# A change to a kernel

A Trainium2 kernel in raw Bass. Each change is traced through the code before it is run; then its result is given, and at the end why.

## The inputs

From the reference program:

~~~python
kernel_name = 'mk_gnn_resnorm_d4_gnn_r8_b416d5'
~~~

The reference program's inputs, by name, type and shape:

~~~text
x: float32 [6250, 48]
src: int32 [206250]
dst: int32 [206250]
edge_attr_40: float32 [206250, 40]
edge_weight: float32 [206250]
edge_weight1: float32 [206250, 1]
node_type_119: int32 [6250]
node_vec: float32 [6250]
L1_gnn_w_rel1: float32 [48, 48]
L1_gnn_w_root1: float32 [48, 48]
L1_gnn_b1: float32 [48]
L1_gnn_w_rel2: float32 [48, 48]
L1_gnn_w_root2: float32 [48, 48]
L1_gnn_b2: float32 [48]
L2_gnn_W1: float32 [48, 40]
L2_gnn_b1: float32 [48]
L2_gnn_W2: float32 [48, 48]
L2_gnn_b2: float32 [48]
L2_gnn_emb: float32 [119, 32]
L2_gnn_adaptW: float32 [32, 32]
L2_gnn_gamma: float32 [48]
L2_gnn_beta: float32 [48]
L3_gnn_W: float32 [48, 48]
L3_gnn_b: float32 [48]
~~~

## The kernel

This version passes the check below. Parts that the changes do not touch are left out, as marked.

~~~python
from contextlib import ExitStack
import concourse.bass as bass
from concourse import mybir
F32 = mybir.dt.float32
I32 = mybir.dt.int32
U32 = mybir.dt.uint32
BF16 = mybir.dt.bfloat16
F16 = mybir.dt.float16
ALU = mybir.AluOpType
ACT = mybir.ActivationFunctionType
AX = mybir.AxisListType
P = 128
H = 48
N = 6250
NT = -(-N // P)
NP = NT * P
HT = 13
LOOPS = 62
T = 2 * HT * LOOPS
EP = T * P
Q = 124
W = EP // Q
HE = HT * P
NEL = 119
G = 32
R = 40
CUTOFF = 6.0
EPS = 1e-5
BIG = 1e30
NTAB = 5
TROWS = NP + P
UW = H + 1 + G
DW = 10
DH = 64
# ... lines 35 to 39 left out
PADN = NP - 1
# ... lines 41 to 43 left out
PI = 3.141592653589793
def build(nc, x_n, dst_r, dst_c, src_c, src_f, e1_r, e1_c, ew_c, attr_t, z_f, nv_n,
          emb_t, emb, adapt_t, w_rel1, w_root1, b1, w_rel2, w_root2, b2,
          m_w1t, m_b1, m_w2t, m_b2, gamma, beta, w3, b3, out):
    xu_tab = nc.dram_tensor("xu_tab", [NP, UW], F32).ap()
    u_edges = nc.dram_tensor("u_edges", [2 * LOOPS, P, HT * G], F32).ap()
    adj = nc.dram_tensor("adj", [P, (NP + DH) * NT], BF16).ap()
    rel_f = nc.dram_tensor("rel_f", [Q, W], BF16).ap()
    sums = [nc.dram_tensor(f"sums{k}", [TROWS, H + 1], F32).ap() for k in range(NTAB)]
    max_tab = nc.dram_tensor("max_tab", [NP, 1], F32).ap()
    row_tab = nc.dram_tensor("row_tab", [NP, H], F32).ap()
    hmv_tab = nc.dram_tensor("hmv_tab", [NP, UW], F32).ap()
    hg_edges = nc.dram_tensor("hg_edges", [2 * LOOPS, P, HT * UW], F32).ap()
    with ExitStack() as ctx:
        def sb(name, shape, dt=F32):
            return ctx.enter_context(nc.sbuf_tensor(name, shape, dt))
        def sem(name):
            return ctx.enter_context(nc.semaphore(name))
        X = sb("X", [P, NT, H])
        HN = sb("HN", [P, NT, H])
        HMV = sb("HMV", [P, NT + 1, 3, UW], BF16)
        ACC = sb("ACC", [P, NT + 1, AW])
        rel_c = sb("rel_c", [P, T])
        ex_c = sb("ex_c", [P, T])
        cw_c = sb("cw_c", [P, T])
        src_i = sb("src_i", [P, T + 2 * HT], I32)
        hoff = sb("hoff", [1, Q], I32)
        coff = sb("coff", [1, Q], I32)
# ... lines 72 to 75 left out
        nv = sb("nv", [P, NT])
        iota_f = sb("iota_f", [P, 2 * P])
        iota_p = sb("iota_p", [P, 2])
# ... lines 79 to 92 left out
        gam = sb("gam", [P, H])
        bet = sb("bet", [P, H])
# ... lines 95 to 97 left out
        ev = sb("ev", [NEL, 2 * G])
        embt = sb("embt", [G, NEL])
        adt = sb("adt", [G, G])
        half_pi = sb("half_pi", [P, 1])
# ... lines 102 to 114 left out
        rel_r = sb("rel_r", [Q, W], BF16)
        bad = sb("bad", [P, 8])
        bad_1 = sb("bad_1", [P, 1])
        flag = sb("flag", [1, 1], I32)
        diff = sb("diff", [P, HT])[:, :]
        diff2 = sb("diff2", [P, HT])[:, :]
        ACC_flat = ACC[:, :, :].rearrange("p a b -> p (a b)")
        HMV_flat = HMV[:, :, :, :].rearrange("p a c b -> p (a c b)")
        WORK = 28270
        work = sb("work", [P, WORK])
        def carve(at, rows, *shape):
            n = 1
            for s in shape:
                n *= s
            assert at[0] + n <= WORK, (at[0] + n, WORK)
            v = work[0:rows, at[0]:at[0] + n]
            at[0] += n
            if len(shape) == 2:
                v = v.rearrange("p (a b) -> p a b", b=shape[1])
            if len(shape) == 3:
                v = v.rearrange("p (a b c) -> p a b c", b=shape[1], c=shape[2])
            return v
# ... lines 137 to 139 left out
        g_rows = carve(a, P, UW)
# ... lines 141 to 150 left out
        g_oh = carve(a, P, NP)
        g_hmv = carve([at_oh], P, NT, UW)
        a = [at_oh]
        g_dst_b = carve(a, P, W)
        g_e1_b = carve(a, P, W)
        g_pen = carve(a, P, W)
        ps = ctx.enter_context(nc.psum_tensor("ps", [P, 8 * 512], F32))
        a = [0]
        dr_i = carve(a, Q, W)
        dr_f = carve(a, Q, W)
        e1_s = carve(a, Q, W)
        rst_f = carve(a, Q, W)
        rst_b = carve(a, Q, W)
        mx_f = carve(a, Q, W)
        mx_b = carve(a, Q, W)
        v_rest = work[:, 0:NT * G].rearrange("p (a b) -> p a b", b=G)
        base_i = carve(a, P, T)
        dc_i = carve(a, P, T)
        tmp_c = ACC_flat[:, 0:T]
        ohz = carve(a, NEL, NP)
        z_b = ohz
        xu = carve([NT * G], P, NT, UW)
        prep_end = a[0]
        a = [0]
        a = [0]
        idx_st = carve(a, P, 2, HT)
        G_ring = carve(a, P, 2, HT, UW)
        G_parts = G_ring.bitcast(BF16)
# ... lines 179 to 198 left out
        hwin = [carve(a, P, 3 * UW).bitcast(BF16) for _ in range(2)]
        eq = [carve(a, P, HT, P // 2).bitcast(BF16) for _ in range(2)]
        s1t = [carve(a, 2 * H + 1, PC) for _ in range(2)]
        hg = [carve(a, P, HT, UW) for _ in range(2)]
        gate = [carve(a, P, HT, H) for _ in range(2)]
        u_s = [carve(a, P, HT, G) for _ in range(2)]
        uv = carve(a, P, HT, G)
# ... lines 206 to 210 left out
        first = carve(a, P, HT)
# ... lines 212 to 214 left out
        parts = carve(a, P, NT, 3 * H // 2).bitcast(BF16)
        cat = carve(a, P, NT, 2 * H + 1)
        cat_t = carve([a[0]], P, NT, P)
# ... lines 218 to 223 stand in the diff
        agg = carve(l_at, P, NT, H + 1)
        ld = [carve(l_at, P, NT, H + 1) for _ in range(2)]
        tc = cat[:, :, 0:H]
# ... lines 227 to 231 left out
        gw_step = sem("gw_step")
        edge_ends = sem("edge_ends")
# ... lines 234 to 239 stand in the diff
        rel_rows_made = sem("rel_rows_made")
        rel_stored = sem("rel_stored")
        zeros_made = sem("zeros_made")
        tabs_zeroed = sem("tabs_zeroed")
        ohz_made = sem("ohz_made")
        ev_mm = sem("ev_mm")
        ev_made = sem("ev_made")
        uv_mm = sem("uv_mm")
# ... lines 248 to 252 left out
        shifted = sem("shifted")
# ... lines 254 to 256 left out
        cos_arg = sem("cos_arg")
        cos_made = sem("cos_made")
# ... lines 259 to 261 left out
        win_taken = sem("win_taken")
        cleared = sem("cleared")
        carried = sem("carried")
        adj_stored = sem("adj_stored")
        store_turn = sem("store_turn")
        piece_done = sem("piece_done")
# ... lines 268 to 273 left out
        xu_made = sem("xu_made")
        xu_stored = sem("xu_stored")
# ... lines 276 to 291 left out
        dve_step = sem("dve_step")
# ... lines 293 to 348 left out
        def ps_run(bank, off, n, w):
            c = 512 * bank + off
            return ps[:, c:c + n * w].rearrange("p (a b) -> p a b", b=w)
# ... lines 352 to 355 left out
        pick_runs = [(0, 6, ps_run(5, 0, 6, UW)), (6, 6, ps_run(6, 0, 6, UW)), (12, 1, ps_run(2, 0, 1, UW))]
# ... lines 357 to 360 left out
        g_sums = ps[:, 0:NT * 64].rearrange("p (i c) -> p i c", c=64)
        part_sums = [ps[:, 1024 * h:1024 * (h + 1)].rearrange("p (w c) -> p w c", c=512) for h in range(2)]
        win_ps = [ps[:, 512 * (4 + j):512 * (4 + j) + WN] for j in range(4)]
        uv_ps = ps[:, 0:NT * 2 * G].rearrange("p (i c) -> p i c", c=2 * G)
        conv_ps = [ps[:, 512 * (3 + b):512 * (3 + b) + 10 * H].rearrange("p (a b) -> p a b", b=H) for b in range(5)]
        def read_flag(eng):
            eng.wait_ge(flag_made, 1)
            return eng.value_load(flag[0:1, 0:1], min_val=0, max_val=1)
        block = ctx.enter_context(nc.Block())
# ... lines 370 to 383 stand in the diff
                             (b1c[0:H, :], m_b1.unsqueeze(1)), (b1c[H:2 * H, :], m_b1.unsqueeze(1)),
# ... lines 385 to 392 stand in the diff
            sp.wait_ge(zeros_made, 1)
            for k in range(NTAB):
# ... lines 395 to 397 left out
            sp.wait_ge(xu_made, 1)
            sp.dma_start(xu_tab.rearrange("(i p) f -> p i f", p=P), xu).then_inc(xu_stored, 16)
            for k in range(TAIL):
                c = N * NT + k * 1024
                n = min(1024, (NP + DH) * NT - c)
                sp.dma_start(adj[:, c:c + n], zero[:, :].bitcast(BF16)[:, 0:n]).then_inc(adj_stored, 16)
            path = read_flag(sp)
            with sp.If(path < 1):
                sp.sem_inc(u_free[0], 1)
                sp.sem_inc(u_free[1], 1)
                with sp.Fori(0, LOOPS) as g:
                    for h in range(2):
                        sp.wait_ge(passes[0]["gathered"][h], (g + 1) * (16 * HT))
                        sp.dma_start(u_edges[bass.ds(g * 2 + h, 1)].rearrange("a p f -> (a p) f").rearrange("p (k f) -> p k f", f=G),
                                     G_ring[:, h, :, H + 1:UW]).then_inc(u_stored[h], 16)
# ... lines 413 to 415 left out
                        sp.wait_ge(piece_done, g * 2 + (h + 1))
# ... lines 417 to 419 left out
                        sp.dma_start(adj[:, bass.ds(c, DH * NT)], piece[h][:, 0:DH * NT]).then_inc(adj_stored, 16)
# ... lines 421 to 448 left out
            def general_rows(n, table, rows):
                sp.wait_ge(g_ready, n)
                sp.dma_start(table.rearrange("(i p) f -> p i f", p=P), rows).then_inc(g_tab, 16)
                sp.dma_start(g_dst_i.bitcast(I32), dst_c).then_inc(g_in, 16)
            with sp.If(path > 0):
                sp.wait_ge(g_ready, 1)
                sp.dma_start(g_dst_i.bitcast(I32), dst_c).then_inc(g_in, 16)
                sp.dma_start(g_e1, e1_c).then_inc(g_in, 16)
                with sp.Fori(0, Q) as q:
                    sp.wait_ge(g_seg_used, q + 1)
                    sp.sem_inc(store_turn, 1)
                    sp.dma_start(g_dst_b.bitcast(I32), dst_r[bass.ds(q, 1), :].to_broadcast([P, W])).then_inc(g_seg_in, 16)
                    sp.dma_start(g_e1_b, e1_r[bass.ds(q, 1), :].to_broadcast([P, W])).then_inc(g_seg_in, 16)
                sp.wait_ge(g_max_made, 1)
                with nc.allow_non_contiguous_dma(reason="one element per node, once"):
                    sp.dma_start(max_tab.rearrange("(i p) f -> p i f", p=P), g_max.unsqueeze(2)).then_inc(g_tab, 16)
# ... lines 465 to 471 left out
            def edge_loads(g, h):
# ... lines 473 to 476 left out
                sp.dma_start(attr_s[h][0:R, :], attr_t[:, bass.ds(n0, PC)]).then_inc(e_in[h], 16)
                sp.dma_start(attr_s[h][R:2 * R, :], attr_t[:, bass.ds(n0 + (HE - PC), PC)]).then_inc(e_in[h], 16)
                sp.dma_start(src_b[h].rearrange("p a b -> p (a b)").bitcast(I32),
                             src_f[bass.ds(n0, HE)].unsqueeze(0).to_broadcast([P, HE])).then_inc(e_in[h], 16)
                sp.dma_start(rel_b[h], rel_f.rearrange("q w -> (q w)")[bass.ds(n0, HE)].unsqueeze(0).to_broadcast([P, HE])).then_inc(e_in[h], 16)
            def u_loads(g, h):
# ... lines 483 to 485 left out
                sp.dma_start(u_s[h].rearrange("p a b -> p (a b)"),
                             u_edges[bass.ds(g * 2 + h, 1)].rearrange("a p f -> (a p) f")).then_inc(u_in[h], 16)
# ... lines 488 to 499 left out
            for k in range(NTAB):
                if k >= 2:
                    sp.wait_ge(sums_added, k - 1)
                sp.dma_start(ld[k % 2], sums[k][0:NP, :].rearrange("(i p) f -> p i f", p=P)).then_inc(sums_in[k % 2], 16)
# ... lines 504 to 510 left out
            sp.dma_start(out[0:full * P, :].rearrange("(i p) f -> p i f", p=P), X[:, 0:full, :]).then_inc(out_stored, 16)
            sp.dma_start(out[full * P:N, :], X[0:N - full * P, full, :]).then_inc(out_stored, 16)
            sp.wait_ge(out_stored, 32)
        @block.gpsimd
        def _(pool):
# ... lines 516 to 534 left out
            def general_gathers(m, table, width, tables):
                pool.wait_ge(g_tab, 16 * tables)
                with pool.Fori(0, T) as t:
                    pool.wait_ge(g_loops[m]["idx"], t + 1)
                    pool.sem_inc(pool_turn, 1)
                    pool.indirect_dma_start(g_rows[:, 0:width], None, table,
                                            bass.IndirectOffsetOnAxis(ap=g_idx_s.bitcast(U32), axis=0)).then_inc(g_loops[m]["row"], 16)
            def node_numbers(n):
                pool.wait_ge(g_ready, n)
                nc.gpsimd.iota(g_nodes.bitcast(I32), [[1, NP]], base=0, channel_multiplier=0).then_inc(g_iota, 1)
# ... lines 545 to 556 left out
            def scatter(g):
                for h in range(2):
                    pool.wait_ge(sidx_made[h], g + 1)
                    pool.wait_ge(smm_taken, g * 2 + h + 1)
                    for j in range(HT):
# ... lines 562 to 564 left out
                        pool.indirect_dma_start(sums[s % NTAB], bass.IndirectOffsetOnAxis(ap=sidx[h].bitcast(U32)[:, j:j + 1], axis=0),
# ... lines 566 to 573 left out
        def _(act):
# ... lines 575 to 577 left out
            def stage(k):
                pz = passes[k]
                def indices(g, h):
                    act.wait_ge(pz["used"][h], g + 1)
                    nc.scalar.copy(idx_st.bitcast(I32)[:, h, :], src_i[:, bass.ds(g * (2 * HT) + h * HT, HT)]).then_inc(pz["idx_ready"][h], 1)
                def columns(g, h):
                    wait(act, win_ready[h], g)
# ... lines 585 to 597 stand in the diff
                        if j == 8:
                            indices(g + h, 1 - h)
                            columns(g + 1, h)
                        c = act.value_load(toff[0:1, bass.ds(g * (2 * HT) + (h * HT + j), 1)], min_val=0, max_val=(DH - 1) * NT)
# ... lines 602 to 609 stand in the diff
                indices(0, 0)
                columns(0, 0)
                columns(0, 1)
# ... lines 613 to 618 stand in the diff
                    act.wait_ge(cat_turned, 13 * m + b + 1)
                    nc.scalar.copy(cat_t[0:K, 4 * b:4 * b + n, :].rearrange("p a b -> p (a b)"),
                                   ps[0:K, 512 * (b % 3):512 * (b % 3) + n * P]).then_inc(cat_taken, 1)
            act.wait_ge(rank_arg, 1)
# ... lines 623 to 630 stand in the diff
                stage(0)
            with act.If(path > 0):
                act.wait_ge(g_args, 1)
                nc.scalar.activation(ex_c[:, :], ex_c[:, :], ACT.Exp).then_inc(g_exps, 1)
# ... lines 635 to 640 stand in the diff
            act.wait_ge(s1_ones, 1)
            act.wait_ge(hmv_made, 1)
            def window(g, h):
                c = act.value_load(hcol[0:1, bass.ds(g * 2 + h, 1)], min_val=0, max_val=(NT - 1) * 3 * UW)
                nc.scalar.copy(hwin[h], HMV_flat[:, bass.ds(c, 6 * UW)]).then_inc(hwin_made[h], 1)
# ... lines 646 to 653 left out
            def third(g, general, first=False):
                for h in range(2):
                    wait(act, gate_mm[h], g)
                    for c in range(2):
                        act.wait_ge(z_mm, g * 4 + (2 * h + c + 1))
                        nc.scalar.activation(s1t[h][0:2 * H, c * CH:(c + 1) * CH], z_ps[c], ACT.Silu, bias=b1c[:, 0:1]).then_inc(silu_done, 1)
                    act.wait_ge(picked[h], g + 1)
                    wait(act, msg_made[h], g)
                    if general:
                        act.sem_inc(g_turn, 1)
                        nc.scalar.dma_start(hg[h].rearrange("p a b -> p (a b)"),
                                            hg_edges[bass.ds(g * 2 + h, 1)].rearrange("a p f -> (a p) f")).then_inc(g_hg_in, 16)
# ... lines 666 to 680 left out
                    elif not first:
                        take_sums(g - 1, 1)
            with act.If(path < 1):
                third(0, False, first=True)
                with act.Fori(1, LOOPS) as g:
                    third(g, False)
            with act.If(path > 0):
                third(0, True, first=True)
# ... lines 689 to 693 left out
            act.wait_ge(cat_made, 3)
            conv(2, H)
            sqrt_step(5)
# ... lines 697 to 703 stand in the diff
            for i in range(NT):
                ins = nc.tensor.matmul(uv_ps[:, i, :], ohz[:, i * P:(i + 1) * P], ev[:, :], start=True, stop=True)
            ins.then_inc(uv_mm, 1)
            pe.wait_ge(carry_out, 1)
            for c in range(4):
                ins = nc.tensor.transpose(ps[0:1, 7 * 512 + c * Q:7 * 512 + (c + 1) * Q], carry[:, c:c + 1], ident[0:Q, 0:Q])
            ins.then_inc(carry_rows, 1)
            pe.wait_ge(carry_scanned, 1)
            for c in range(2):
                ins = nc.tensor.transpose(ps[0:Q, 7 * 512 + 4 * Q + 4 * c:7 * 512 + 4 * Q + 4 * c + 1], cscan[0:1, c, :], ident[0:1, 0:1])
            nc.tensor.transpose(ps[0:1, 7 * 512:7 * 512 + P], bad_1[:, :], ident[:, :]).then_inc(carry_back, 1)
            pe.wait_ge(exp_made, 1)
            pe.wait_ge(uv_taken, 1)
            for b in range(HT):
                ins = nc.tensor.transpose(ps[:, b * P:b * P + Q], rst_b[:, b * P:(b + 1) * P], ident[0:Q, 0:Q])
            ins.then_inc(ex_turned, 1)
            def first_pass():
# ... lines 721 to 724 left out
                def window_products(g, h, j):
                    nc.tensor.matmul(win_ps[(h * HT + j) % 4], low_oh[h][:, j, :], win_oh[h][:, j, :], start=True, stop=False)
                    return pe.value_load(toff[0:1, bass.ds(g * (2 * HT) + (h * HT + j), 1)], min_val=0, max_val=(DH - 1) * NT)
                def windows(g, h, sums=None):
                    if sums:
                        pe.wait_ge(pz["oh_ready"][sums[1]], sums[0] + 1)
                        pe.wait_ge(pz["gathered"][sums[1]], (sums[0] + 1) * (16 * HT))
# ... lines 732 to 742 stand in the diff
                        if sums and 2 * j < HT:
                            tile_sums(sums[1], range(2 * j, min(2 * j + 2, HT)))
                def tile_sums(h, tiles):
# ... lines 746 to 778 left out
            def conv(m, source, K, rhs):
                pe.wait_ge(cat_made, m + 1)
                for b in range(13 + 1):
                    if b < 13:
                        if b >= 3:
                            pe.wait_ge(cat_taken, 13 * m + b - 2)
                        for i in range(4 * b, min(4 * b + 4, NT)):
                            c = 512 * (b % 3) + (i % 4) * P
                            ins = nc.tensor.transpose(ps[0:K, c:c + P], source[:, i, :], ident[:, :])
                        ins.then_inc(cat_turned, 1)
                    if b >= 1:
                        pe.wait_ge(cat_taken, 13 * m + b)
                        for i in range(4 * b - 4, min(4 * b, NT)):
                            ins = nc.tensor.matmul(conv_ps[i // 10][:, i % 10, :], cat_t[0:K, i, :], rhs, start=True, stop=True)
                ins.then_inc(conv_done, 1)
            path = read_flag(pe)
            def general_sums(m, rows, width):
                pe.wait_ge(g_ready, {G_FIRST: 2, 2: 3, 3: 4, 5: 6}[m])
                for b in range(7):
                    nc.tensor.matmul(ps[:, b * 512:(b + 1) * 512], zero[:, 0:P], zero[:, :], start=True, stop=False,
                                     skip_group_check=True)
                pe.sem_inc(g_loops[m]["mm"], 1)
                with pe.Fori(0, T) as t:
                    pe.wait_ge(g_loops[m]["row"], t * 16 + 16)
                    pe.wait_ge(g_loops[m]["oh"], t + 1)
                    for w in range(NT):
# ... lines 805 to 810 stand in the diff
            with pe.If(path > 0):
                general_sums(G_FIRST, g_wrows, AW)
# ... lines 813 to 819 left out
            def first_product(g, h):
# ... lines 821 to 826 left out
                pe.nop().then_inc(z_used[h], 1)
# ... lines 828 to 874 left out
        def _(dve):
            V = nc.vector
            n_step = [0]
            def step(ins):
                n_step[0] += 1
                ins.then_inc(dve_step, 1)
                dve.wait_ge(dve_step, n_step[0])
            def tt(o, x, y, op):
                step(V.tensor_tensor(o, x, y, op))
            def ts(o, x, s1, op0, s2=None, op1=None):
                step(V.tensor_scalar(o, x, s1, s2, op0, op1) if op1 is not None else V.tensor_scalar(o, x, s1, None, op0))
# ... lines 886 to 891 left out
            step(V.memset(HMV[:, NT, :, :], 0.0))
# ... lines 893 to 898 left out
            step(V.memset(half_pi[:, :], PI / 2))
            dve.wait_ge(consts_made, 2)
            step(V.tensor_copy(iota_f[:, :], iota_i[:, :]))
            step(V.tensor_copy(iota_p[:, :], ip_i[:, :]))
            ts(dump_i[:, :], iota_p[:, 0:1], float(NP), ALU.add)
            ts(ident[:, :], iota_f[:, 0:P], iota_p[:, 0:1], ALU.is_equal)
            step(V.tensor_copy(ident_b[:, :], ident[:, :]))
            step(V.tensor_copy(iota_b[:, :], iota_i[:, :]))
            ts(rank_w[:, 0:1], iota_p[:, 0:1], -LN3, ALU.mult, 63 * LN3, ALU.add)
            V.tensor_scalar(rank_w[:, 1:2], iota_p[:, 0:1], LN3, -63 * LN3, ALU.mult, ALU.add).then_inc(rank_arg, 1)
# ... lines 909 to 918 stand in the diff
            tt(toff[:, :].rearrange("p (q k) -> p q k", k=HT), biq[0:1, :, :], biq[0:1, :, 0].unsqueeze(2).to_broadcast([1, Q, HT]), ALU.subtract)
            ts(toff[:, :], toff[:, :], NT, ALU.mult)
            step(V.memset(coff[:, :], 0))
            tt(coff[:, 1:Q], hoff[:, 1:Q], hoff[:, 0:Q - 1], ALU.subtract)
            tt(win_c[:, 0:T], dc_i.bitcast(I32), bi, ALU.subtract)
            step(V.memset(src_i[:, T:T + 2 * HT], 0))
            step(V.memset(win_c[:, T:T + 2 * HT], 0.0))
            ts(low_c[:, 0:T].bitcast(I32), src_i[:, 0:T], 7, ALU.logical_shift_right)
            step(V.scalar_tensor_tensor(out=win_c[:, 0:T], in0=win_c[:, 0:T], scalar=float(NT), in1=low_c[:, 0:T].bitcast(I32), op0=ALU.mult, op1=ALU.add))
            ts(low_c.bitcast(I32), src_i[:, 0:T + 2 * HT], P - 1, ALU.bitwise_and)
            step(V.tensor_copy(low_c, low_c.bitcast(I32)))
            ts(base_c[:, :], bi.rearrange("p (q k) -> p q k", k=HT)[:, :, 0], -P, ALU.bitwise_and)
            tt(rel_c[:, :].rearrange("p (q k) -> p q k", k=HT), dc_i.bitcast(I32).rearrange("p (q k) -> p q k", k=HT),
               bc(base_c[:, :], HT), ALU.subtract)
# ... lines 933 to 938 stand in the diff
            step(V.tensor_copy(dr_f, dri))
            dve.wait_ge(edge_ends, 32)
# ... lines 941 to 945 left out
            tt(mx_f[:, 0:W - 1], mx_b[:, 0:W - 1], mx_b[:, 1:W], ALU.is_gt)
            step(V.tensor_reduce(bad[0:Q, 0:1], mx_f[:, 0:W - 1], AX.X, ALU.max))
            tt(bad[0:Q, 1:2], mx_b[:, W - 1:W], next_f[:, :], ALU.is_gt)
            tt(rst_f[:, 0:HT], tiles[:, :, P - 1], tiles[:, :, 0], ALU.subtract)
            step(V.tensor_reduce(bad[0:Q, 2:3], rst_f[:, 0:HT], AX.X, ALU.max))
            ts(bad[0:Q, 2:3], bad[0:Q, 2:3], float(DW - 1), ALU.is_gt)
            tt(rst_f[:, 0:HT - 1], tiles[:, 1:HT, 0], tiles[:, 0:HT - 1, 0], ALU.subtract)
            tt(rst_f[:, HT - 1:HT], next_f[:, :], tiles[:, HT - 1, 0].unsqueeze(1), ALU.subtract)
            step(V.tensor_reduce(bad[0:Q, 7:8], rst_f[:, 0:HT], AX.X, ALU.max))
            ts(bad[0:Q, 7:8], bad[0:Q, 7:8], float(DW - 1), ALU.is_gt)
            tt(bad[0:Q, 3:4], mx_b[:, W - 1:W], mx_b[:, 0:1], ALU.subtract)
            ts(bad[0:Q, 3:4], bad[0:Q, 3:4], float(DH - 1), ALU.is_gt)
            tt(bad[0:Q, 4:5], next_f[:, :], mx_b[:, 0:1], ALU.subtract)
            ts(bad[0:Q, 4:5], bad[0:Q, 4:5], float(DH), ALU.is_gt)
            ts(bad[0:1, 5:6], mx_b[0:1, 0:1], 0.0, ALU.is_gt)
# ... lines 961 to 970 stand in the diff
            d0, d1 = dr_f[:, 0:1], dr_f[:, W - 1:W]
            tt(pen[:, 0:1], prev_f[:, :], d0, ALU.not_equal)
            tt(pen[:, 1:2], next_f[:, :], d1, ALU.not_equal)
            tt(pen[:, 2:3], d0, d1, ALU.not_equal)
            ts(pen[:, :], pen[:, :], -BIG, ALU.mult)
            step(V.tensor_copy(carry[:, 0:1], mx_f[:, W - 1:W]))
# ... lines 977 to 980 left out
            step(V.tensor_copy(crow[:, :, :], ps[0:1, 7 * 512:7 * 512 + 4 * Q].rearrange("p (a b) -> p a b", b=Q)))
            step(V.memset(cscan[:, :, :], -BIG))
            step(V.tensor_tensor_scan(cst[:, 0, :], crow[:, 1, :], crow[:, 0, :], -BIG, ALU.add, ALU.max))
            step(V.tensor_tensor_scan(cst[:, 1, ::-1], crow[:, 3, ::-1], crow[:, 2, ::-1], -BIG, ALU.add, ALU.max))
# ... lines 985 to 987 left out
            step(V.tensor_reduce(bad_1[0:1, :], ps[0:1, 7 * 512:7 * 512 + P], AX.X, ALU.max))
            step(V.tensor_copy(flag[:, :], bad_1[0:1, :]))
            V.engine_nop().then_inc(flag_made, 1)
            for c in range(2):
                tt(cin[:, c:c + 1], ps[0:Q, 7 * 512 + 4 * Q + 4 * c:7 * 512 + 4 * Q + 4 * c + 1], pen[:, c:c + 1], ALU.add)
            tt(mx_f, mx_f, mx_b, ALU.max)
            for c, d in ((0, d0), (1, d1)):
# ... lines 995 to 1008 stand in the diff
            step(V.memset(xu[:, :, H:H + 1], 1.0))
            V.engine_nop().then_inc(xu_made, 1)
            split([HMV[:, 0:NT, c, H + 1:UW] for c in range(3)], uv_ps[:, :, G:2 * G], v_rest)
            V.engine_nop().then_inc(uv_taken, 1)
            dve.wait_ge(ex_turned, 1)
            step(V.tensor_copy(ex_c[:, :].rearrange("p (q b) -> p b q", b=HT),
                               ps[:, 0:HT * P].rearrange("p (b q) -> p b q", q=P)[:, :, 0:Q]))
            V.memset(idx_st.rearrange("p a b -> p (a b)"), 0.0).then_inc(ex_taken, 1)
            dve.wait_ge(xu_stored, 16)
            folds = [0]
            def scatter_operands(k):
                pz = passes[k]
                ns = 1 if k == 0 else 0
                n_fold = folds[0]
                folds[0] += 2 * LOOPS
                def fold(g, h):
                    n = (g * 2 + h + n_fold) * 3
                    dve.wait_ge(pz["used"][h], g + 2)
                    c = dve.value_load(acol[0:1, bass.ds(g * 2 + h, 1)], min_val=0, max_val=(NT - 1) * AW)
# ... lines 1028 to 1030 left out
                    else:
                        V.engine_nop().then_inc(fold_step, 1)
                    V.tensor_reduce(fold_s[h][:, :, 0:H + ns], v, AX.X, ALU.add).then_inc(fold_step, 1)
                    dve.wait_ge(fold_step, n + 2)
                    V.tensor_tensor(ACC_flat[:, bass.ds(c, 2 * AW)], ACC_flat[:, bass.ds(c, 2 * AW)],
# ... lines 1036 to 1043 left out
                def operands(g, h, first=False, last=False):
# ... lines 1045 to 1055 left out
                    if k == 0:
# ... lines 1057 to 1059 left out
                        V.tensor_tensor(gw[h], G_ring[:, h, :, 0:H + 1], bc(ex_c[:, bass.ds(t0, HT)], H + 1), ALU.mult).then_inc(gw_step, 1)
# ... lines 1061 to 1094 left out
            def take_products(k):
                def take(i, r):
# ... lines 1097 to 1099 left out
                    V.tensor_reduce(ACC_flat[:, bass.ds(i * AW, H)], v, AX.X, ALU.add).then_inc(block_summed, 1)
# ... lines 1101 to 1107 left out
            def layernorm(v, o, sq, gain=None, shift=None):
# ... lines 1109 to 1114 left out
                V.tensor_scalar(st[:, 1, :], st[:, 1, :], 1.0 / H, EPS, ALU.mult, ALU.add).then_inc(sqrt_in, 1)
# ... lines 1116 to 1127 left out
            def general_start(n, tables=True):
                V.engine_nop().then_inc(g_ready, 1)
# ... lines 1130 to 1135 left out
            def general_loop(m, index, body):
                lp = g_loops[m]
                with dve.Fori(0, T) as t:
# ... lines 1139 to 1142 left out
                    V.tensor_tensor(g_idx_s.bitcast(I32), index[:, bass.ds(t, 1)], g_zero, ALU.add).then_inc(lp["idx"], 1)
# ... lines 1144 to 1149 left out
            def first_body(t):
                one_hot_rows(t)
                dve.wait_ge(g_loops[G_FIRST]["row"], t * 16 + 16)
                V.tensor_tensor(g_wrows[:, 0:H + 1], g_rows[:, 0:H + 1], ex_c[:, bass.ds(t, 1)].to_broadcast([P, H + 1]),
                                ALU.mult).then_inc(g_loops[G_FIRST]["oh"], 1)
# ... lines 1155 to 1165 left out
            def general_first():
# ... lines 1167 to 1170 left out
                V.engine_nop().then_inc(g_seg_used, 1)
# ... lines 1172 to 1185 left out
                V.engine_nop().then_inc(g_max_made, 1)
                general_loop(G_MAX, g_dst, max_body)
                V.engine_nop().then_inc(g_args, 1)
# ... lines 1189 to 1196 left out
            with dve.If(path < 1):
                scatter_operands(0)
                V.engine_nop().then_inc(first_pass_over, 1)
# ... lines 1200 to 1202 left out
            ts(deg[:, :], ACC[:, 0:NT, H + 1], 1.0, ALU.add)
            ts(st[:, 4, :], ACC[:, 0:NT, H], 1e-30, ALU.max)
            step(V.reciprocal(st[:, 5, :], st[:, 4, :]))
            tt(ta, ACC[:, 0:NT, 0:H], bc(st[:, 5, :], H), ALU.mult)
            V.tensor_scalar(tb, ta, 0.0, None, ALU.min).then_inc(elu_in, 1)
            dve.wait_ge(elu_in, 1)
            ts(ta, ta, 0.0, ALU.max)
            dve.wait_ge(elu_out, 1)
            step(V.scalar_tensor_tensor(out=ta, in0=tb, scalar=-1.0, in1=ta, op0=ALU.add, op1=ALU.add))
            tt(ta, ta, X[:, :, :], ALU.add)
            layernorm(ta, X[:, :, :], tb)
            table_rows(X[:, :, :])
            V.engine_nop().then_inc(rows_made, 1)
            def make_cat(first):
# ... lines 1217 to 1222 stand in the diff
                general_layer(3, 2, 3)
            make_cat(True)
            dve.wait_ge(conv_done, 1)
            for b in range(5):
                n = min(10, NT - 10 * b)
                ts(HN[:, 10 * b:10 * b + n, :], conv_ps[b][:, 0:n, :], 0.0, ALU.max)
            table_rows(HN[:, :, :])
            V.engine_nop().then_inc(rows_made, 1)
# ... lines 1231 to 1236 left out
            for b in range(5):
                n = min(10, NT - 10 * b)
                tt(ta[:, 10 * b:10 * b + n, :], conv_ps[b][:, 0:n, :], X[:, 10 * b:10 * b + n, :], ALU.add)
            layernorm(ta, X[:, :, :], tb)
            tt(ta, X[:, :, :], bc(nv[:, :], H), ALU.mult)
# ... lines 1242 to 1253 left out
            V.engine_nop().then_inc(hmv_made, 1)
            def own(s, v):
                dve.wait_ge(s, v)
            def turned_one_hots(g, h):
# ... lines 1258 to 1260 left out
                V.tensor_scalar(oh_t[h][:, 1, :], rel_b[h], iota_p[:, 1:2], None, ALU.is_equal).then_inc(oht_made[h], 1)
            def equals(g, h):
# ... lines 1263 to 1265 left out
                V.tensor_tensor(eq[h], src_b[h].bitcast(I32), bc(src_i[:, bass.ds(t0, HT)], P), ALU.is_equal).then_inc(eq_made[h], 1)
            def targets(g, h):
# ... lines 1268 to 1270 left out
                V.tensor_scalar(first, smm[h][:, :, H + 1], rank_c[:, 0:1], 2.0, ALU.mult, ALU.is_gt).then_inc(idx_step, 1)
                V.tensor_copy(srcf, src_i[:, bass.ds(t0, HT)]).then_inc(idx_step, 1)
                own(idx_step, n * 4 + 2)
                V.tensor_scalar(diff, srcf, -1.0, dump_i[:, 0:1], ALU.mult, ALU.add).then_inc(idx_step, 1)
                own(idx_step, n * 4 + 3)
                V.tensor_tensor(diff2, first, diff, ALU.mult).then_inc(idx_step, 1)
# ... lines 1277 to 1281 left out
            def messages(g, h):
# ... lines 1283 to 1287 left out
                V.tensor_tensor(uv, u_s[h], hg[h][:, :, H + 1:UW], ALU.mult).then_inc(msg_step, 1)
                own(msg_step, n * 8 + 1)
                V.tensor_reduce(adp, uv, AX.X, ALU.add).then_inc(msg_step, 1)
# ... lines 1291 to 1294 left out
                V.tensor_tensor(m[:, :, 0:H], m[:, :, 0:H], hg[h][:, :, 0:H], ALU.mult).then_inc(msg_step, 1)
                V.tensor_copy(m[:, :, H], hg[h][:, :, H])
                own(msg_step, n * 8 + 4)
                V.tensor_tensor(m[:, :, 0:H], m[:, :, 0:H], bc(cw_c[:, bass.ds(t0, HT)], H), ALU.mult).then_inc(msg_step, 1)
# ... lines 1299 to 1337 left out
            V.engine_nop().then_inc(sums_used, 1)
# ... lines 1339 to 1342 left out
            V.engine_nop().then_inc(cat_made, 1)
# ... lines 1344 to 1352 left out
            V.engine_nop().then_inc(rows_made, 1)
# ... lines 1354 to 1362 left out
            V.engine_nop().then_inc(out_made, 1)
# ... lines 1364 to 1366 left out
def kernel(**inputs):
# ... lines 1368 to 1375 left out
    dst, src = pad(arr("dst"), EP, PADN), pad(arr("src"), EP, PADN)
# ... lines 1377 to 1402 left out
~~~

## The check

Each version is built for the chip and then run in the instruction-level simulator with its race detector on. The run must end, and the outputs must be finite and agree with the reference within bounds. A version can fail by a data race, a semaphore race, a deadlock, NaN or inf, wrong values, a read of memory that it has not written, or a refusal by the build. The simulator fills memory that was never written with NaN and refuses most reads of bytes that still belong to an earlier tile.

## Change 1, to the kernel above

~~~diff
--- before.py
+++ after.py
@@ -218,6 +218,7 @@
         t_at = [a[0]]
         ta = carve(t_at, P, NT, H)
         tb = carve(t_at, P, NT, H)
+        ta_i, cosine = cat_t[:, :, :].rearrange("p a b -> p (a b)")[:, 0:T], cat_t[:, :, :].rearrange("p a b -> p (a b)")[:, T:2 * T]
         a[0] += NT * P
         l_at = [a[0]]
         blocks = [carve(a, P, P * NT // 2).bitcast(BF16).rearrange("p (d a) -> p d a", a=NT) for _ in range(AB)]
@@ -234,6 +235,9 @@
         pool_turn = sem("pool_turn")
         idx_step = sem("idx_step")
         msg_step = sem("msg_step")
+        edges_loaded = sem("edges_loaded")
+        types_loaded = sem("types_loaded")
+        emb_loaded = sem("emb_loaded")
         prep_loaded = sem("prep_loaded")
         wts_loaded = sem("wts_loaded")
         consts_made = sem("consts_made")
@@ -370,14 +374,17 @@
         @block.sync
         def _(sp):
             for dst, src in ((dr_i.bitcast(I32), dst_r), (e1_s, e1_r), (dc_i.bitcast(I32), dst_c),
-                             (base_i.bitcast(I32), dst_c[0:1, :].to_broadcast([P, T])),
-                             (src_i[:, 0:T], src_c), (cw_c[:, :], ew_c), (X[:, :, :], x_n), (nv[:, :], nv_n),
-                             (z_b.bitcast(I32), z_f.unsqueeze(0).to_broadcast([NEL, NP]))):
-                sp.dma_start(dst, src).then_inc(prep_loaded, 16)
+                             (base_i.bitcast(I32), dst_c[0:1, :].to_broadcast([P, T])), (src_i[:, 0:T], src_c)):
+                sp.dma_start(dst, src).then_inc(edges_loaded, 16)
+            sp.dma_start(z_b.bitcast(I32), z_f.unsqueeze(0).to_broadcast([NEL, NP])).then_inc(types_loaded, 16)
             sp.wait_ge(edges_init, 1)
             with nc.allow_non_contiguous_dma(reason="one element per row, once"):
                 sp.dma_start(prev_i[1:Q, :], dst_r[0:Q - 1, W - 1:W]).then_inc(edge_ends, 16)
                 sp.dma_start(next_i[0:Q - 1, :], dst_r[1:Q, 0:1]).then_inc(edge_ends, 16)
+            for dst, src in ((ev[:, 0:G], emb), (embt[:, :], emb_t), (adt[:, :], adapt_t)):
+                sp.dma_start(dst, src).then_inc(emb_loaded, 16)
+            for dst, src in ((X[:, :, :], x_n), (nv[:, :], nv_n), (cw_c[:, :], ew_c)):
+                sp.dma_start(dst, src).then_inc(prep_loaded, 16)
             for dst, src in ((wcat[0:H, 0, :], w_rel1), (wcat[H:2 * H, 0, :], w_root1), (wcat[2 * H:2 * H + 1, 0, :], b1.unsqueeze(0)),
                              (wcat[0:H, 1, :], w_rel2), (wcat[H:2 * H, 1, :], w_root2), (wcat[2 * H:2 * H + 1, 1, :], b2.unsqueeze(0)),
                              (w1t[0:R, 0:H], m_w1t), (w1t[R:2 * R, H:2 * H], m_w1t),
@@ -385,8 +392,7 @@
                              (w2b[0:H, 0:H], m_w2t), (w2b[H:2 * H, H:2 * H], m_w2t),
                              (w2b[2 * H:2 * H + 1, 0:H], m_b2.unsqueeze(0)), (w2b[2 * H:2 * H + 1, H:2 * H], m_b2.unsqueeze(0)),
                              (w3s[:, :], w3), (b3b[:, :], b3.unsqueeze(0).to_broadcast([P, H])),
-                             (gam[:, :], gamma.unsqueeze(0).to_broadcast([P, H])), (bet[:, :], beta.unsqueeze(0).to_broadcast([P, H])),
-                             (ev[:, 0:G], emb), (embt[:, :], emb_t), (adt[:, :], adapt_t)):
+                             (gam[:, :], gamma.unsqueeze(0).to_broadcast([P, H])), (bet[:, :], beta.unsqueeze(0).to_broadcast([P, H]))):
                 sp.dma_start(dst, src).then_inc(wts_loaded, 16)
             sp.wait_ge(rel_rows_made, 1)
             sp.dma_start(rel_f, rel_r[:, :]).then_inc(rel_stored, 16)
@@ -585,13 +591,16 @@
                     nc.scalar.copy(win_s[:, h, :], win_c[:, bass.ds(g * (2 * HT) + h * HT, HT)])
                     nc.scalar.copy(low_s[:, h, :], low_c[:, bass.ds(g * (2 * HT) + h * HT, HT)]).then_inc(stage_step, 1)
                 def windows(g, h, first=False):
+                    if not first:
+                        c = act.value_load(coff[0:1, bass.ds(g * 2 + h, 1)], min_val=0, max_val=(DH - 1) * NT)
                     if isinstance(g, int):
                         act.wait_ge(cleared, 2)
                     else:
                         act.wait_ge(adj_stored, g * 32 + 16 * (TAIL + h - 1))
                     if not first:
-                        c = act.value_load(coff[0:1, bass.ds(g * 2 + h, 1)], min_val=0, max_val=(DH - 1) * NT)
+                        act.wait_ge(win_taken, g * (2 * HT) + h * HT)
                         nc.scalar.copy(piece[h][:, 0:NT], piece[1 - h][:, bass.ds(c, NT)]).then_inc(carried, 1)
+                        act.nop().then_inc(piece_done, 1)
                     else:
                         act.nop().then_inc(carried, 1)
                     for j in range(HT):
@@ -602,8 +611,6 @@
                         act.wait_ge(win_mm, g * (2 * HT) + (h * HT + j + 1))
                         ins = nc.scalar.copy(piece[h][:, bass.ds(c, WN)], win_ps[(h * HT + j) % 4])
                         ins.then_inc(win_taken, 1)
-                    act.wait_ge(win_taken, g * (2 * HT) + (h + 1) * HT)
-                    act.nop().then_inc(piece_done, 1)
                 def both(g, first=False):
                     for h in range(2):
                         windows(g, h, first and h == 0)
@@ -613,6 +620,8 @@
                 both(0, first=True)
                 with act.Fori(1, LOOPS) as g:
                     both(g)
+                act.wait_ge(win_taken, T)
+                act.nop().then_inc(piece_done, 1)
             def conv(m, K):
                 for b in range(13):
                     n = min(4, NT - 4 * b)
@@ -623,8 +632,6 @@
             nc.scalar.activation(rank_w[:, :], rank_w[:, :], ACT.Exp).then_inc(rank_made, 1)
             act.wait_ge(shifted, 1)
             nc.scalar.activation(rst_b, mx_b, ACT.Exp).then_inc(exp_made, 1)
-            act.wait_ge(cos_arg, 1)
-            nc.scalar.activation(tmp_c, tmp_c, ACT.Sin, scale=-PI / CUTOFF, bias=half_pi[:, :]).then_inc(cos_made, 1)
             path = read_flag(act)
             with act.If(path < 1):
                 act.wait_ge(ex_taken, 1)
@@ -635,6 +642,8 @@
             act.wait_ge(elu_in, 1)
             nc.scalar.activation(tb, tb, ACT.Exp).then_inc(elu_out, 1)
             sqrt_step(1)
+            act.wait_ge(cos_arg, 1)
+            nc.scalar.activation(cosine, cosine, ACT.Sin, scale=-PI / CUTOFF, bias=half_pi[:, :]).then_inc(cos_made, 1)
             conv(0, 2 * H + 1)
             conv(1, 2 * H + 1)
             sqrt_step(2)
@@ -697,7 +706,7 @@
             sqrt_step(6)
         @block.tensor
         def _(pe):
-            pe.wait_ge(wts_loaded, 16 * 21)
+            pe.wait_ge(emb_loaded, 16 * 3)
             nc.tensor.matmul(ps[0:NEL, 7 * 512:7 * 512 + G], embt[:, :], adt[:, :], start=True, stop=True).then_inc(ev_mm, 1)
             pe.wait_ge(ev_made, 1)
             pe.wait_ge(ohz_made, 1)
@@ -732,11 +741,12 @@
                     pe.wait_ge(win_ready[h], g + 1)
                     wait(pe, win_taken, g * (2 * HT) + h * HT)
                     c = window_products(g, h, 0)
-                    pe.wait_ge(carried, g * 2 + (h + 1))
                     for j in range(HT):
                         last_c = c
                         if j + 1 < HT:
                             c = window_products(g, h, j + 1)
+                        if j == 0:
+                            pe.wait_ge(carried, g * 2 + (h + 1))
                         wait(pe, win_taken, g * (2 * HT) + (h * HT + j))
                         nc.tensor.matmul(win_ps[(h * HT + j) % 4][:, 0:NT], ident_b[:, :], piece[h][:, bass.ds(last_c, NT)],
                                          start=False, stop=True).then_inc(win_mm, 1)
@@ -805,6 +815,7 @@
                         ins = nc.tensor.matmul(g_sums[:, w, 0:width], g_oh[:, w * P:(w + 1) * P], rows[:, 0:width],
                                                start=False, stop=False, skip_group_check=True)
                     ins.then_inc(g_loops[m]["mm"], 1)
+            pe.wait_ge(wts_loaded, 16 * 18)
             with pe.If(path < 1):
                 first_pass()
                 product(0)
@@ -909,10 +920,7 @@
             dve.wait_ge(rank_made, 1)
             step(V.tensor_copy(rank_b[:, :], rank_w[:, 0:1]))
             step(V.tensor_copy(rank_c[:, :], rank_w[:, 1:2]))
-            dve.wait_ge(prep_loaded, 16 * 9)
-            V.tensor_scalar(ohz, z_b.bitcast(I32), iota_p[0:NEL, 0:1], None, ALU.is_equal).then_inc(ohz_made, 1)
-            dve.wait_ge(ev_mm, 1)
-            V.tensor_copy(ev[:, G:2 * G], ps[0:NEL, 7 * 512:7 * 512 + G]).then_inc(ev_made, 1)
+            dve.wait_ge(edges_loaded, 16 * 5)
             bi = base_i.bitcast(I32)
             biq = bi.rearrange("p (q k) -> p q k", k=HT)
             ts(hoff[:, :], biq[0:1, :, 0], NT, ALU.mult)
@@ -933,6 +941,10 @@
             ts(acol[:, :], base_c[0:1, :], AW / P, ALU.mult)
             step(V.memset(hcol[:, :], 0))
             ts(hcol[:, 0:Q], base_c[0:1, :], 3 * UW / P, ALU.mult)
+            dve.wait_ge(types_loaded, 16)
+            V.tensor_scalar(ohz, z_b.bitcast(I32), iota_p[0:NEL, 0:1], None, ALU.is_equal).then_inc(ohz_made, 1)
+            dve.wait_ge(ev_mm, 1)
+            V.tensor_copy(ev[:, G:2 * G], ps[0:NEL, 7 * 512:7 * 512 + G]).then_inc(ev_made, 1)
             dri = dr_i.bitcast(I32)
             ts(base_r[:, :], dri[:, 0:1], -P, ALU.bitwise_and)
             V.tensor_tensor(rel_r[:, :], dri, base_r[:, :].to_broadcast([Q, W]), ALU.subtract).then_inc(rel_rows_made, 1)
@@ -961,10 +973,10 @@
             tt(tmp_c[:, 0:T - 2], dc_i.bitcast(I32)[:, 2:T], dc_i.bitcast(I32)[:, 0:T - 2], ALU.is_equal)
             step(V.tensor_reduce(bad[:, 6:7], tmp_c[:, 0:T - 2], AX.X, ALU.max))
             step(V.tensor_reduce(bad_1[:, :], bad[:, :], AX.X, ALU.max))
-            step(V.memset(rst_b, -BIG))
+            step(V.memset(rst_b[:, W - 1:W], -BIG))
             tt(rst_b[:, 0:W - 1], dr_f[:, 0:W - 1], dr_f[:, 1:W], ALU.not_equal)
             ts(rst_b[:, 0:W - 1], rst_b[:, 0:W - 1], -BIG, ALU.mult)
-            step(V.memset(rst_f, -BIG))
+            step(V.memset(rst_f[:, 0:1], -BIG))
             step(V.tensor_copy(rst_f[:, 1:W], rst_b[:, 0:W - 1]))
             step(V.tensor_tensor_scan(mx_f, rst_f, e1_s, -BIG, ALU.add, ALU.max))
             step(V.tensor_tensor_scan(mx_b[:, ::-1], rst_b[:, ::-1], e1_s[:, ::-1], -BIG, ALU.add, ALU.max))
@@ -995,14 +1007,7 @@
                 ts(mx_b, dr_f, d, ALU.not_equal, -BIG, ALU.mult)
                 step(V.scalar_tensor_tensor(out=mx_f, in0=mx_b, scalar=cin[:, c:c + 1], in1=mx_f, op0=ALU.add, op1=ALU.max))
             V.tensor_tensor(mx_b, e1_s, mx_f, ALU.subtract).then_inc(shifted, 1)
-            ts(dc_i.bitcast(I32), cw_c[:, :], 0.5 / CUTOFF, ALU.mult)
-            step(V.scalar_tensor_tensor(out=tmp_c, in0=dc_i.bitcast(I32), scalar=-2 * CUTOFF, in1=cw_c[:, :], op0=ALU.mult, op1=ALU.add))
-            step(V.scalar_tensor_tensor(out=tmp_c, in0=tmp_c, scalar=-1.0, in1=tmp_c, op0=ALU.mult, op1=ALU.max))
-            ts(tmp_c, tmp_c, -CUTOFF, ALU.add)
-            V.scalar_tensor_tensor(out=tmp_c, in0=tmp_c, scalar=-1.0, in1=tmp_c, op0=ALU.mult, op1=ALU.max).then_inc(cos_arg, 1)
-            dve.wait_ge(cos_made, 1)
-            ts(tmp_c, tmp_c, -0.5, ALU.mult, 0.5, ALU.add)
-            step(V.scalar_tensor_tensor(out=cw_c[:, :], in0=cw_c[:, :], scalar=CUTOFF, in1=tmp_c, op0=ALU.is_lt, op1=ALU.mult))
+            dve.wait_ge(prep_loaded, 16 * 3)
             dve.wait_ge(uv_mm, 1)
             step(V.tensor_copy(xu[:, :, H + 1:UW], uv_ps[:, :, 0:G]))
             step(V.tensor_copy(xu[:, :, 0:H], X[:, :, :]))
@@ -1217,6 +1222,15 @@
                 step(V.tensor_copy(cat[:, :, 0:H], ACC[:, 0:NT, 0:H]))
                 step(V.tensor_copy(cat[:, :, H:2 * H], (X if first else HN)[:, :, :]))
                 V.memset(cat[:, :, 2 * H:2 * H + 1], 1.0).then_inc(cat_made, 1)
+            periods = ta_i.bitcast(I32)
+            ts(periods, cw_c[:, :], 0.5 / CUTOFF, ALU.mult)
+            step(V.scalar_tensor_tensor(out=cosine, in0=periods, scalar=-2 * CUTOFF, in1=cw_c[:, :], op0=ALU.mult, op1=ALU.add))
+            step(V.scalar_tensor_tensor(out=cosine, in0=cosine, scalar=-1.0, in1=cosine, op0=ALU.mult, op1=ALU.max))
+            ts(cosine, cosine, -CUTOFF, ALU.add)
+            V.scalar_tensor_tensor(out=cosine, in0=cosine, scalar=-1.0, in1=cosine, op0=ALU.mult, op1=ALU.max).then_inc(cos_arg, 1)
+            dve.wait_ge(cos_made, 1)
+            ts(cosine, cosine, -0.5, ALU.mult, 0.5, ALU.add)
+            step(V.scalar_tensor_tensor(out=cw_c[:, :], in0=cw_c[:, :], scalar=CUTOFF, in1=cosine, op0=ALU.is_lt, op1=ALU.mult))
             with dve.If(path < 1):
                 take_products(0)
             with dve.If(path > 0):
~~~

### Trace

1. The diff, in order.
- `ta_i` and `cosine` are views of `cat_t`, columns 0:1612 and 1612:3224.
- Three load semaphores are added: `edges_loaded` (5 DMAs), `types_loaded` (1) and `emb_loaded` (3). `prep_loaded` keeps 3 DMAs and `wts_loaded` 18.
- ACT `windows`: the `coff` load moves up, a `win_taken` wait precedes the carry copy, and `piece_done` is raised one window later, with one final raise after the loop.
- The Sin moves behind `sqrt_step(1)`.
- PE waits `emb_loaded` first, takes `carried` after product 1, and takes `wts_loaded` before `first_pass`.
- DVE: `ohz` and `ev` move down, the fills of `rst_b` and `rst_f` shrink, and the cosine block leaves its place after `shifted` for one after `make_cat`'s definition.

2. Load counts. The old `prep_loaded` list has 9 DMAs: 5 edge loads, z, X, nv and cw. The split is 5+1+3, and the waits are 80, 16 and 48. Weights go from 21 to 18, with 3 in `emb_loaded` and a PE wait of 48. Each wait equals the full total of its semaphore, so no partial count can satisfy it. The new emb loads sit behind `edges_init`. The old PE wait also needed DMAs behind `edges_init` before `ev_mm`, and DVE waited on `ev_mm` earlier than it does now, so this adds no cycle.

3. Could a weight be read too early, now that `ev_mm` no longer implies 21 loads? The printed reader `b1c` on ACT follows `z_mm`, a PE product behind `wait_ge(wts_loaded, 16 * 18)`. `general_sums` reads only `zero`, one-hots and rows. `layernorm` with gain comes after conv work on PE. The bodies that read `gam` are left out, so nothing is claimed of them beyond this.

4. Early readers. The `hoff`, `toff`, `low_c` and `rel_c` steps read `base_i`, `dc_i` and `src_i`, all in the five edge loads. `z_b` is read after `types_loaded`. `X` is read in the xu copy after `prep_loaded` 48. `cw_c` is first read in the moved block, after that same wait.

5. Fills. W = 1612*128/124 = 1664. `rst_b` column 1663 is filled and 0:1663 computed; `rst_f` column 0 is filled and 1:1664 copied. Every column of both scans has a writer.

6. `piece_done`, with n = 2g+h. Window 0 raises nothing. Window 1 waits `win_taken` 13, issues the copy and raises the count to 1: piece 0 is finished. A middle window, n=20, waits `win_taken` 260 and raises to 20, meaning piece 19 is done. The last window, n=123, raises to 123; after the loop `win_taken` 1612 = T gives 124. SP waits n+1, so each store sees its whole piece. The Trainium skill's PSUM page warns that a nop's increment does not signal completion of earlier engine work. Here the preceding `win_taken` wait covers every write to the stored piece, and the in-flight carry copy only reads it.

7. Does the later raise deadlock? ACT window n wants TAIL+n-1 stores, the last being store n-2, which needs `piece_done` n-1, raised in window n-1. For n=2: store 0, count 1, raised in window 1. Store n-1 cannot be issued before window n's own nop, so it cannot feed the wait early. SP now holds `u_edges` for (g,1) until window (g,1) starts, and its freed ring half serves (g+1,1), which is later. The lines that pass on `u_free` are left out, but the printed ones form no cycle.

8. PE `carried`. Products 0 and 1 of a window go to different win banks after `win_taken` for all earlier windows. The first read of `piece[h]` is the ident matmul at j=0, and the `carried` wait stands before it. The `coff` load reads a table finished before `flag_made`. Closed.

9. Moved cosine. `cat_t`, `ta` and `tb` share a start. 3224 columns cover `ta` (2352) and 872 of `tb`. The layernorm precedes on DVE, and ACT's Exp on `tb` is closed by `elu_out`. ACT writes `cat_t` in conv(0) after `cat_turned`, which follows `cat_made` and so follows the last cosine step. The Sin on ACT comes after `sqrt_step(1)`, matching DVE's order. `blocks` begin at +6272, beyond both views. Closed.

10. What went with the removed block after `shifted`? It held five `step` waits and `cos_made`. The neighbours on DVE are now `V.tensor_tensor(mx_b, e1_s, mx_f, ALU.subtract).then_inc(shifted, 1)`, then waits on `prep_loaded` and `uv_mm`, then `V.tensor_copy(xu[:, :, H + 1:UW], uv_ps[:, :, 0:G])`. The subtract is not wrapped in `step`.

11. Do their bytes meet? `e1_s` is the third carve, columns 3328:4992, rows 0:124. `xu` starts at 49*32 = 1568 and has 49*81 = 3969 columns, up to 5537. Block i=22 of the first copy writes 1568+22*81+49 = 3399 to 3430, inside `e1_s`. The copy overwrites what the subtract reads. `mx_f` (8320 on) and `mx_b` (9984 on) lie clear.

12. Does either remaining wait order them? `uv_mm` comes from PE after `ev_made` and `ohz_made`, both before the scans, and not from `shifted`. `prep_loaded` comes from DMAs. Neither follows the subtract. Previously `ts(dc_i...)` and its step wait stood between, and `cos_made` too.

13. Does one queue suffice? The Trainium skill's VectorE page says the DRAIN is a start gap and no visibility fence, and that an instruction not held starts earlier; it measures read-after-write and states no guarantee for a write over a pending read. The kernel itself puts `dve.wait_ge(elu_in, 1)` between a read of `ta` and DVE's in-place write of `ta`, a wait whose purpose there is this kind of order. Under a detector that asks for an ordering wait, the pair is unordered in every schedule.

14. Forecast: the counts, the piece handshake and the cosine scratch close. The open place is the first `xu` copy over `e1_s` with the subtract unfinished, a data race independent of the path taken. Doubt remains about whether the detector counts a same-engine write after read.

Verdict before the run: it fails with a data race (chance of passing: 36 in 100).

### Result

The version failed with a data race.

~~~text
RaceCondition: Single-core race (core 0)
WRITE(work) without proper synchronization with prior op READ(work) which is DVE instruction #95, but this WRITE is only synchronized with DVE instructions through #94.
Prior Instruction I-7478 : DVE TensorTensor wait:S[dve_step]>=85 out=[dt.float32@work_set+9984:[[28270, 124], [1, 1664]]] in=[dt.float32@work_set+3328:[[28270, 124], [1, 1664]], dt.float32@work_set+8320:[[28270, 124], [1, 1664]]] op=AluOpType.subtract  update:S[shifted]++1
Current Instruction I-7481 : DVE TensorCopy wait:S[uv_mm]>=1 out=[dt.float32@work_set+1617:[[28270, 128], [81, 49], [1, 32]]] in=[dt.float32@ps_set:[[4096, 128], [64, 49], [1, 32]]]  update:S[dve_step]++1
~~~

## Trying a fix

Steps 10 to 12 found this fault. The subtract is I-7478, DVE #95, reading `work` from 3328 and raising `shifted`; the write is I-7481, the `xu` copy from 1617, whose printed wait is `uv_mm`. DVE's own wait on `shifted` supplies the missing order without restoring the cosine block.

~~~diff
--- before.py
+++ after.py
@@ -1008,4 +1008,5 @@
                 step(V.scalar_tensor_tensor(out=mx_f, in0=mx_b, scalar=cin[:, c:c + 1], in1=mx_f, op0=ALU.add, op1=ALU.max))
             V.tensor_tensor(mx_b, e1_s, mx_f, ALU.subtract).then_inc(shifted, 1)
+            dve.wait_ge(shifted, 1)
             dve.wait_ge(prep_loaded, 16 * 3)
             dve.wait_ge(uv_mm, 1)
~~~

`shifted` rises once, on completion of the subtract, so DVE cannot start either `xu` copy while `e1_s` is being read. ACT's wait for the same count stays valid, and the subtract needs nothing later on DVE, so no cycle appears. The later writes over the preparation area then follow too. What remains is a second fault that the first hid, in the late cosine, the late `piece_done` or left-out readers of weights; the printed orders close, so this weighs little. Chance of passing: 86 in 100.

The patched version passed the check.

The run confirms that the message's pair was the only fault this check met; the patched version was not run on a chip. The patch cures the fault and keeps every hunk of the change. It gives up only the chance for the first `xu` copy to overlap the subtract, an overlap that was the fault. The wait would order the pair equally from directly before that copy, after the two load and product waits.

## Why change 1 failed

The deciding rule comes from the message: on DVE, a write over bytes that an earlier compute instruction of the same engine reads needs a wait or an explicit drain that follows that read.

In the passing kernel the same overlap stood behind the `step` waits of the cosine block, each on a later DVE completion, and behind `cos_made`, which ACT raised after its own wait on `shifted`.

The Trainium skill's VectorE page reports stale data for a same-engine read-after-write with no semaphore between. This pair is a write after a read, and no version here was run on a chip, so the run shows the checker's race and not harm on a chip.

The trace in hindsight. The forecast of the trace was right, and steps 10 to 12 decided it. Step 10 has a false count: "It held five `step` waits and `cos_made`". The removed block held six, four before the `cos_arg` increment and two after `cos_made`. The cause does not depend on that count. Step 9 says that `cat_t`, `ta` and `tb` share a start, which is false of `tb`: `ta` and `tb` are carved in turn from `t_at`, so `tb` starts 2352 columns after `cat_t`. The step's own 872 columns of `tb` agree with that, and its conclusion stands. The result settles the doubt in step 14: the checker does count a same-engine write after a read. Step 3 left the readers of `gam` unproved and step 7 left the `u_free` lines unproved. The patched version passes with those loads and that handshake unchanged.

To carry over. When a block is moved out from between two instructions of one engine, its waits go with it. On DVE, check that some remaining wait or explicit drain still puts the earlier instruction's completion before the later instruction wherever their bytes overlap and at least one of them writes, a write over an earlier read included.
